# A change to a kernel

A Trainium2 kernel in Tile for eight cores. Each change is traced through the code before it is run; then its result is given, and at the end why.

## The inputs

From the reference program:

~~~python
kernel_name = 'mk_conv_preact_d1_conv_nchw128_fff1d3'
_drawn_inputs = setup_float32
def setup_float32(seed: int = 0):
    np.random.seed(seed)
    _w = jnp.asarray
    def _rec_inputs():
        import jax
        import jax.numpy as jnp
        _gk = jax.random.key(0)
        x = -0.0003972 + 0.9999 * jax.random.normal(jax.random.fold_in(_gk, 1), (64, 128, 64, 25), jnp.float32)
        return x
    x = _rec_inputs()
    def _L0_conv_setup():
        import jax, jax.numpy as jnp
        import numpy as np
        N_HEAD = 8
        key = jax.random.key(0)
        ks = jax.random.split(key, 5)
        N, C, T, V = (64, 128, 64, 25)
        x = jax.random.normal(ks[0], (N, C, T, V), dtype=jnp.float32)
        Wa = jax.random.normal(ks[1], (C, C), dtype=jnp.float32) * (1.0 / np.sqrt(C))
        ba = jax.random.normal(ks[2], (C,), dtype=jnp.float32) * 0.01
        Wp = jax.random.normal(ks[3], (C, C), dtype=jnp.float32) * (1.0 / np.sqrt(C))
        bp = jax.random.normal(ks[4], (C,), dtype=jnp.float32) * 0.01
        temp = jnp.ones((N_HEAD, 1), dtype=jnp.float32)
        denom_bias = jnp.zeros((N_HEAD, 1, 1), dtype=jnp.float32)
        return {'x': x, 'Wa': Wa, 'ba': ba, 'Wp': Wp, 'bp': bp, 'temp': temp, 'denom_bias': denom_bias}
    _L0_conv_all = _L0_conv_setup()
    _L0_conv_in = {k: v for k, v in _L0_conv_all.items() if k in ('Wa', 'ba', 'Wp', 'bp', 'temp', 'denom_bias', )}
    del _L0_conv_all
    return {
        "x": x,
        "L0_conv_Wa": _L0_conv_in["Wa"],
        "L0_conv_ba": _L0_conv_in["ba"],
        "L0_conv_Wp": _L0_conv_in["Wp"],
        "L0_conv_bp": _L0_conv_in["bp"],
        "L0_conv_temp": _L0_conv_in["temp"],
        "L0_conv_denom_bias": _L0_conv_in["denom_bias"],
    }
def setup_float32(seed=0):
    import zlib
    import numpy as np
    out = dict(_drawn_inputs(seed))
    spreads = {'L0_conv_temp': (1.0, 0.6), 'L0_conv_denom_bias': (0.0, 2.0)}
    factors = {'L0_conv_Wa': 25.622, 'L0_conv_ba': 200.0, 'L0_conv_Wp': 25.876, 'L0_conv_bp': 8.0}
    for name, (base, spread) in spreads.items():
        noise = np.random.default_rng([zlib.crc32(name.encode()), seed]).standard_normal(out[name].shape)
        drawn = base * np.exp(spread * noise) if base else spread * noise
        out[name] = jnp.asarray(drawn.astype(out[name].dtype))
    for name, factor in factors.items():
        out[name] = (out[name] * factor).astype(out[name].dtype)
    return out
def setup_inputs():
    return {k: jnp.asarray(v).astype(jnp.bfloat16) for k, v in setup_float32(0).items()}
~~~

## The kernel

This version passes the check below. Parts that the changes do not touch are left out, as marked.

~~~python
import numpy as np
import ml_dtypes
from concourse import mybir, bass
from concourse.libnrt import PhysicalAddress, get_dma_mask_from_physical, logical_to_physical_core_id
BF = mybir.dt.bfloat16
F32 = mybir.dt.float32
F16 = mybir.dt.float16
A = mybir.AluOpType
AF = mybir.ActivationFunctionType
AX = mybir.AxisListType.X
EPS_DEN = 1e-8
NB = 13
T = 1600
HALF = [(0, 6), (6, 13)]
LO = [0, 768]
LEN = [768, 832]
RING = 3
PERIOD = 232.9
CHOICE = dict(
    xn='20111000', sqA='22012110', evA='11010010', sqB='00221101', evB='11001000', cr='01000001', sq1='11010101',
    q='10010011', prA='11011000', prB='00000000', pr0='10101111', qT='00010000', cr2='11101110', yA='00001000',
    fA='01001000', gA='00000000', yB='01010000', fB='11110000', gB='00100100')
FIRST = dict(
    bn0=621.5, bn1=930.9, bn2=-96.4, bn3=337.2, f0=-10.9, f1=686.7, f2=-103.4, f3=550.2, f4=-628.1, xn=-22.6,
    WA=-548.5, wA=-244.0, sqA=73.4, TA=454.9, evA=-419.5, WB=-431.9, wB=-28.4, sqB=62.9, TB=84.0, evB=-41.4,
    triA=-249.9, sumA=-130.7, sumB=-177.5, split=-132.4, turn=220.9, cr=-145.3, carA=-21.5, triB=-196.9,
    carB=168.3, lnA=102.2, invA=327.9, mulA=657.0, lnB=5.4, invB=-563.0, mulB=215.3, lgA=393.8, lgB=-131.8,
    sq1=361.5, max0=-347.6, max1=180.6, max2=399.6, max3=22.3, e=-434.6, q=74.7, C=-55.7, d=173.9, lnd=8.1,
    prA=246.9, prB=102.1, pr0=442.3, q2=890.9, qt=400.3, qT=-182.2, triA2=-107.1, sumA2=88.0, sumB2=313.1,
    split2=-255.0, turn2=-147.0, cr2=-24.8, carA2=-263.4, triB2=-60.5, carB2=125.2, ldA=20.7, selA=334.9,
    rA=-461.2, yA=5.1, oA=-308.7, fA=-676.5, gA=-20.0, ldB=-189.3, selB=459.8, rB=-637.2, yB=192.3, oB=84.5,
    fB=396.3, gB=848.5, X=42.3, wait=344.4, N=-286.4, XA=247.3, XB=115.0)
LAG = 0.2
class Plan:
    def __init__(self, pools):
        self.jobs, self.names, self.pools = [], {}, dict(pools)
    def add(self, name, engine, time, after, run, take=None, give=None, at=0.0, rank=0.0):
        kind, s = name.rsplit(".", 1)
        options = engine if isinstance(engine, dict) else {engine: time}
        engine = list(options)[int(CHOICE.get(kind, "0" * 8)[int(s)])]
        job = dict(name=name, kind=kind, engine=engine, time=options[engine], run=run, take=take, options=options,
                   give=give, at=at, rank=rank, after=[self.names[a] for a in after if a in self.names], users=[])
        for a in job["after"]:
            a["users"].append(job)
        self.jobs.append(job)
        self.names[name] = job
    def order(self):
        tail = {}
        for job in reversed(self.jobs):
            tail[job["name"]] = job["time"] + max([tail[u["name"]] + LAG for u in job["users"]], default=0.0)
        key = lambda job: job["rank"] + FIRST.get(job["kind"], -tail[job["name"]])
        free = dict(self.pools)
        engine_free = {}
        left = list(self.jobs)
        done, now, placed, gives = {}, 0.0, [], []
        while left:
            for t, kind in [g for g in gives if g[0] <= now]:
                free[kind] += 1
            gives = [g for g in gives if g[0] > now]
            moved, next_time = False, float("inf")
            for job in sorted(left, key=key):
                if any(a["name"] not in done for a in job["after"]):
                    continue
                engine = job["engine"]
                ready = max([job["at"], engine_free.get(engine, 0.0)] + [
                    done[a["name"]][0] + (LAG if done[a["name"]][1] != engine else 0.06) for a in job["after"]])
                if ready > now + 1e-9:
                    next_time = min(next_time, ready)
                    continue
                if job["take"] and not free[job["take"]]:
                    continue
                if job["take"]:
                    free[job["take"]] -= 1
                end = now + job["time"]
                engine_free[engine] = end
                done[job["name"]] = (end, engine)
                if job["give"]:
                    gives.append((end + LAG, job["give"]))
                placed.append((now, job, engine))
                left.remove(job)
                moved = True
                break
            if not moved:
                next_time = min([next_time] + [g[0] for g in gives])
                assert next_time < float("inf"), [job["name"] for job in left[:9]]
                now = next_time
        return placed
def input_shard_spec():
    return {"x": (("core_a", "core_b", "hbm"), None, None, None)}
def blk_tokens(b):
    return (1472, 1600) if b == 12 else (128 * b, 128 * b + 128)
def const_bf16():
    i = np.arange(128)
    eye = np.eye(128)
    tri = (i[:, None] <= i[None, :]).astype(np.float32)
    late = (i[:, None] >= 64).astype(np.float32)
    head = (i[:, None] // 16 == np.arange(8)[None, :]).astype(np.float32)
    cols = [eye, tri, tri * late, np.ones((128, 128)), np.ones((128, 128)) * late, head]
    return np.concatenate(cols, axis=1).astype(ml_dtypes.bfloat16)
def const_carry():
    cm = np.zeros((128, T), np.float32)
    t = np.arange(T)
    for k in range(12):
        cm[k] = cm[32 + k] = t >= 128 * (k + 1)
    return cm.astype(ml_dtypes.bfloat16)
def const_select():
    m = np.zeros((NB + 1, 8, NB, 8, 16), np.float32)
    for b in range(NB):
        for h in range(8):
            m[b, h, b, h] = -1.0
            m[NB, h, b, h] = 1.0
    return m.reshape(112, NB * 128).astype(np.float16)
def const_f32():
    i = np.arange(128)
    eye = np.eye(128)
    avg = (i[:, None] // 4 == i[None, :] // 4) * 0.25
    return np.concatenate([eye, avg, np.ones((128, 128))], axis=1).astype(np.float32)
def kernel(tc, ins, outs):
    nc = tc.nc
    ctx = nc.allow_low_precision(reason="bf16 operands of fp32 accumulations")
    with ctx:
        _kernel(tc, nc, ins, outs)
def _kernel(tc, nc, ins, outs):
    V, S, G, PE = nc.vector, nc.scalar, nc.gpsimd, nc.tensor
# ... lines 125 to 130 left out
    with tc.sbuf_pool(name="const", bufs=1) as cp, \
# ... lines 132 to 136 left out
        xs = [cp.tile([128, T], BF, name=f"x{s}") for s in range(8)]
        land = [lp.tile([128, 7, T], BF, name=f"land{k}") for k in range(RING)]
        cb = cp.tile([128, 5 * 128 + 8], BF, name="cb")
        cf = cp.tile([128, 384], F32, name="cf")
        cm = cp.tile([128, T], BF, name="cm")
        sel = cp.tile([112, NB, 128], F16, name="sel")
        wa_n = cp.tile([128, 128], BF, name="wa_n")
        wp_n = cp.tile([128, 128], BF, name="wp_n")
        vec = cp.tile([128, 2], BF, name="vec")
        tmpb = cp.tile([128, 8], BF, name="tmpb")
# ... lines 147 to 159 left out
        eye, tri, tri12, ones, ones64 = (cb[:, 128 * k:128 * k + 128] for k in range(5))
        eyef, avgf, onesf = (cf[:, 128 * k:128 * k + 128] for k in range(3))
        waT = cp.tile([128, 128], BF, name="waT")
        wpT = cp.tile([128, 128], BF, name="wpT")
        tb = cp.tile([128, 8], BF, name="tb")
        bias = cp.tile([128, 2], F32, name="bias")
        t0 = smp.tile([128, 1024], BF, name="T", tag="s")
        PE.transpose(t0[:, 0:128], wa_n[:], eye)
        PE.transpose(t0[:, 128:256], wp_n[:], eye)
        V.tensor_copy(out=waT[:], in_=t0[:, 0:128])
        V.tensor_scalar(out=wpT[:], in0=t0[:, 128:256], scalar1=-1.0, scalar2=None, op0=A.mult)
        V.tensor_tensor(out=tb[:], in0=tmpb[:], in1=cb[:, 640:648], op=A.mult)
        V.tensor_copy(out=bias[:, 1:2], in_=vec[:, 1:2])
        s0 = smp.tile([128, 512], F32, name="sm", tag="s")
        PE.matmul(s0[:, 0:1], lhsT=waT[:], rhs=vec[:, 1:2], start=True, stop=True)
        V.tensor_tensor(out=bias[:, 0:1], in0=vec[:, 0:1], in1=s0[:, 0:1], op=A.subtract)
        crs = [cp.tile([128, 128], BF, name=f"cr{k}") for k in range(4)]
        hls = [cp.tile([128, 44], BF, name=f"hl{k}") for k in range(4)]
        for c in crs + hls:
            V.memset(c[:], 0.0)
        eyeh = cp.tile([128, 128], F16, name="eyeh")
        V.tensor_copy(out=eyeh[:], in_=eye)
        def copy(engine, out, in_):
            if engine == "act":
                S.activation(out=out, in_=in_, func=AF.Identity)
            else:
                V.tensor_copy(out=out, in_=in_)
        epsb = cp.tile([128, 1], F32, name="epsb")
        V.memset(epsb[:], 1e-5)
        tinyb = cp.tile([128, 1], F32, name="tinyb")
        V.memset(tinyb[:], 1e-18)
        mvs = cp.tile([128, 8, 2], F32, name="mvs")
        rs = cp.tile([128, 2, 8], F32, name="rs")
        qs = [cp.tile([128, NB + 1, 8], F32, name=f"q{k}") for k in range(3)]
        for q in qs:
            V.memset(q[:, NB], 0.0)
        SL = [slice(LO[h], LO[h] + LEN[h]) for h in range(2)]
        ENG = dict(dve=V, pool=G, act=S)
        plan = Plan(dict(big=3, s=2))
        def add_stats(s):
            t = {}
            for k in range(4):
                def run(engine, k=k):
                    if k == 0:
                        t["st"] = wp.tile([128, 4, 6], F32, name="st", bufs=3)
                    V.bn_stats(out=t["st"][:, k], in_=xs[s][:, 400 * k:400 * k + 400])
                    if k == 3:
                        V.bn_aggr(out=mvs[:, s], in_=t["st"][:])
                plan.add(f"bn{k}.{s}", "dve", 0.485 + 0.1 * (k == 3), [f"bn{k - 1}.{s}"] if k else [], run,
                         at=1.4 + 0.3 * k if s == 0 else 4.0 + 1.25 * s, rank=PERIOD * s)
        def add_norm(a, z):
            n = z - a
            mean, var = mvs[:, a:z, 0], mvs[:, a:z, 1]
            t = {}
            def f0(engine):
                m2 = t["m2"] = wp.tile([128, 6], F32, name="m2")
                V.tensor_tensor(out=m2[:, 0:n], in0=mean, in1=mean, op=A.mult)
                V.tensor_tensor(out=var, in0=var, in1=m2[:, 0:n], op=A.add)
            def f1(engine):
                p = t["p"] = smp.tile([128, 512], F32, name="avg", tag="s")
                PE.matmul(p[:, 0:2 * n], lhsT=avgf, rhs=mvs[:, a:z].rearrange("p s k -> p (s k)"),
                          start=True, stop=True)
            def f2(engine):
                m2, g = t["m2"], wp.tile([128, 6, 2], F32, name="g")
                t["g"] = g
                V.tensor_copy(out=g[:, 0:n].rearrange("p s k -> p (s k)"), in_=t["p"][:, 0:2 * n])
                V.tensor_tensor(out=m2[:, 0:n], in0=g[:, 0:n, 0], in1=g[:, 0:n, 0], op=A.mult)
                V.tensor_tensor(out=m2[:, 0:n], in0=g[:, 0:n, 1], in1=m2[:, 0:n], op=A.subtract)
            def f3(engine):
                m2 = t["m2"]
                S.activation(out=m2[:, 0:n], in_=m2[:, 0:n], func=AF.Ln, bias=epsb[:])
                S.activation(out=rs[:, 0, a:z], in_=m2[:, 0:n], func=AF.Exp, scale=-0.5)
            def f4(engine):
                m2, g = t["m2"], t["g"]
                V.tensor_tensor(out=m2[:, 0:n], in0=g[:, 0:n, 0], in1=rs[:, 0, a:z], op=A.mult)
                V.tensor_scalar(out=rs[:, 1, a:z], in0=m2[:, 0:n], scalar1=-1.0, scalar2=bias[:, 1:2],
                                op0=A.mult, op1=A.add)
            last = [f"bn3.{s}" for s in range(a, z)]
            r = PERIOD * a
            plan.add(f"f0.{a}", "dve", 0.33, last, f0, rank=r)
            plan.add(f"f1.{a}", "pe", 0.1, [f"f0.{a}"], f1, take="s", rank=r)
            plan.add(f"f2.{a}", "dve", 0.46, [f"f1.{a}"], f2, give="s", rank=r)
            plan.add(f"f3.{a}", "act", 0.43, [f"f2.{a}"], f3, rank=r)
            for s in range(a, z):
                plan.add(f"f4.{s}", "dve", 0.33 if s == a else 0.001, [f"f3.{a}"], f4 if s == a else lambda engine: None,
                         rank=r)
        def add_sample(s):
            t = {}
            r = PERIOD * s
            b_of = [range(*HALF[h]) for h in range(2)]
            def add(name, engine, time, after, run, **kw):
                plan.add(f"{name}.{s}", engine, time, [a if "." in a else f"{a}.{s}" for a in after], run, rank=r, **kw)
            def before(k, *names):
                return [f"{n}.{s - k}" for n in names]
            def pad(p):
                return [p[:, c0:min(c0 + 512, 1024)] for c0 in (0, 512)]
            def xn(engine):
                t["xn"] = wp.tile([128, T], BF, name="xn", bufs=5)
# ... lines 258 to 261 left out
                    ENG[engine].tensor_scalar(out=t["xn"][:], in0=xs[s][:], scalar1=rs[:, 0, s:s + 1],
                                              scalar2=rs[:, 1, s:s + 1], op0=A.mult, op1=A.add)
            add("xn", dict(pool=1.65, dve=0.65, act=1.6), 0, ["f4"] + before(5, "oA", "oB"), xn)
            def wmat(h):
                def run(engine):
                    p = t["w", h] = bigp.tile([128, 1024], F32, name="big")
                    for c0 in range(0, LEN[h], 512):
                        n = min(512, LEN[h] - c0)
                        a = LO[h] + c0
                        PE.matmul(p[:, c0:c0 + n], lhsT=waT[:], rhs=t["xn"][:, a:a + n], start=True, stop=True)
                return run
            def wout(h):
                def run(engine):
                    if "w" not in t:
                        t["w"] = wp.tile([128, T], BF, name="w", bufs=4)
                    S.activation(out=t["w"][:, SL[h]], in_=t["w", h][:, 0:LEN[h]], func=AF.Identity, bias=bias[:, 0:1])
                return run
            def square(h):
                def run(engine):
                    if "sq" not in t:
                        t["sq"] = wp.tile([128, T], BF, name="sq", bufs=3)
                    w = t["w"][:, SL[h]]
                    if engine == "act":
                        S.activation(out=t["sq"][:, SL[h]], in_=w, func=AF.Square)
                    else:
                        ENG[engine].tensor_tensor(out=t["sq"][:, SL[h]], in0=w, in1=w, op=A.mult)
                return run
            def transposes(h):
                def run(engine):
                    tp = t["T", h] = smp.tile([128, 1024], BF, name="T", tag="s")
                    for b in b_of[h]:
                        a, z = blk_tokens(b)
                        c0 = 128 * (b - HALF[h][0])
                        PE.transpose(tp[:, c0:c0 + 128], t["sq"][:, a:z], eye)
                return run
            def evacuate(h):
                def run(engine):
                    if "sqT" not in t:
                        t["sqT"] = wp.tile([128, NB, 128], BF, name="sqT")
                    b0, b1 = HALF[h]
                    src = t["T", h][:, 0:128 * (b1 - b0)].rearrange("p (b c) -> p b c", c=128)
                    copy(engine, t["sqT"][:, b0:b1], src)
                return run
            for h, H in enumerate("AB"):
                add("W" + H, "pe", 0.42, ["xn"], wmat(h), take="big")
                add("w" + H, "act", (0.79, 0.84)[h], ["W" + H] + before(4, "yA", "yB"), wout(h), give="big")
                add("sq" + H, dict(pool=(1.6, 1.72)[h], dve=(0.47, 0.5)[h], act=(0.84, 0.9)[h]), 0, ["w" + H] + before(3, "mulA", "mulB"),
                    square(h))
                add("T" + H, "pe", 0.44, ["sq" + H], transposes(h), take="s")
                add("ev" + H, dict(dve=(0.47, 0.53)[h], act=(0.69, 0.8)[h]), 0, ["T" + H] + before(2, "triA", "sumB", "triB", "sq1"),
                    evacuate(h), give="s")
            def first_half(key):
                def run(engine):
                    p = t[key, 0] = bigp.tile([128, 1024], F32, name="big")
                    for b in b_of[0]:
                        PE.matmul(p[:, 128 * b:128 * b + 128], lhsT=t[key][:, b], rhs=tri, start=b % 4 == 0, stop=False,
                                  skip_group_check=True)
                return run
            def sums(key, h):
                def run(engine):
                    for b in range(6 * h, 6 * h + 6):
                        PE.matmul(t[key, 0][:, 1008 + b:1009 + b], lhsT=t[key][:, b], rhs=ones[:, 0:1], start=False,
                                  stop=False, skip_group_check=True)
                return run
            def split(key, hl):
                def run(engine):
                    sums = t[key, 0][:, 1008:1020]
                    V.tensor_copy(out=hl[:, 0:12], in_=sums)
                    V.tensor_tensor(out=hl[:, 32:44], in0=sums, in1=hl[:, 0:12], op=A.subtract)
                return run
            def turn_sums(key, hl):
                def run(engine):
                    PE.matmul(t[key, 0][0:44, 768:896], lhsT=hl[:], rhs=eye, start=False, stop=False,
                              skip_group_check=True)
                return run
            def copy_sums(key, cr):
                def run(engine):
                    copy(engine, cr[0:44, :], t[key, 0][0:44, 768:896])
                return run
            def second_half(key):
                def run(engine):
                    p = t[key, 1] = bigp.tile([128, 1024], F32, name="big")
                    for b in b_of[1]:
                        c0 = 128 * (b - 6)
                        w = 64 if b == 12 else 128
                        m = tri12[:, 64:128] if b == 12 else tri
                        PE.matmul(p[:, c0:c0 + w], lhsT=t[key][:, b], rhs=m, start=c0 % 512 == 0, stop=False,
                                  skip_group_check=True)
                return run
            def carry(key, cr, h):
                def run(engine):
                    for c0 in range(0, LEN[h], 512):
                        w = min(512, LEN[h] - c0)
                        PE.matmul(t[key, h][:, c0:c0 + w], lhsT=cr[:], rhs=cm[:, LO[h] + c0:LO[h] + c0 + w],
                                  start=False, stop=True, skip_group_check=True)
                return run
            def add_cumsum(key, u, k, inA, inB):
                add("triA" + u, "pe", 0.4, inA, first_half(key), take="big")
                add("sumA" + u, "pe", 0.16, ["triA" + u], sums(key, 0))
                add("sumB" + u, "pe", 0.16, ["sumA" + u] + inB, sums(key, 1))
                add("split" + u, "dve", 0.3, ["sumB" + u] + before(2, "turn" + u), split(key, hls[k]))
                add("turn" + u, "pe", 0.12, ["split" + u], turn_sums(key, hls[k]))
                add("cr" + u, dict(dve=0.2, act=0.17), 0, ["turn" + u] + before(2, "carA" + u, "carB" + u),
                    copy_sums(key, crs[k]))
                add("carA" + u, "pe", 0.4, ["cr" + u], carry(key, crs[k], 0))
                add("triB" + u, "pe", 0.45, inB, second_half(key), take="big")
                add("carB" + u, "pe", 0.43, ["cr" + u, "triB" + u], carry(key, crs[k], 1))
            add_cumsum("sqT", "", 2 * (s % 2), ["evA"], ["evB"])
            def log(h):
                def run(engine):
                    t["l", h] = wp.tile([128, 832], F32, name="l")
                    S.activation(out=t["l", h][:, 0:LEN[h]], in_=t["sqT", h][:, 0:LEN[h]], func=AF.Ln, bias=tinyb[:])
                return run
            def inverse(h):
                def run(engine):
                    if "ratio" not in t:
                        t["ratio"] = wp.tile([128, T], BF, name="ratio")
                    S.activation(out=t["ratio"][:, SL[h]], in_=t["l", h][:, 0:LEN[h]], func=AF.Exp, scale=-1.0)
                return run
            def ratio(h):
                def run(engine):
                    x = t["ratio"][:, SL[h]]
                    V.tensor_scalar(out=x, in0=x, scalar1=1e12, scalar2=None, op0=A.min)
                    V.tensor_tensor(out=x, in0=x, in1=t["sq"][:, SL[h]], op=A.mult)
                return run
            def logits(h):
                def run(engine):
                    if h == 0:
                        t["sm"] = smp.tile([128, 512], F32, name="sm", tag="s")
                    for b in b_of[h]:
                        a, z = blk_tokens(b)
                        PE.matmul(t["sm"][:, 8 * b:8 * b + 8], lhsT=t["ratio"][:, a:z], rhs=tb[:], start=b == 0,
                                  stop=False, skip_group_check=True)
                return run
            for h, H in enumerate("AB"):
                add("ln" + H, "act", 0.84, ["car" + H], log(h), give="big")
                add("inv" + H, "act", 0.79, ["ln" + H] + before(2, "lgA", "lgB"), inverse(h))
                add("mul" + H, "dve", (0.87, 0.92)[h], ["inv" + H], ratio(h))
            add("lgA", "pe", 0.15, ["mulA", "mulB"], logits(0), take="s")
            add("lgB", "pe", 0.18, ["lgA"], logits(1))
            def plus1(engine):
                t["sq1"] = wp.tile([128, NB, 128], BF, name="sq1")
                ENG[engine].tensor_scalar(out=t["sq1"][:].rearrange("p b c -> p (b c)"),
                                          in0=t["sqT"][:].rearrange("p b c -> p (b c)"),
                                          scalar1=1.0, scalar2=1.0, op0=A.mult, op1=A.add)
            add("sq1", dict(dve=0.5, pool=1.7), 0, ["evA", "evB"] + before(2, "prA", "prB"), plus1)
            def max0(engine):
                t["mx"] = wp.tile([128, 8], BF, name="mx")
                V.tensor_reduce(out=t["mx"][:], in_=t["sm"][:, 0:104].rearrange("p (b h) -> p h b", h=8), axis=AX, op=A.max)
            def max1(engine):
                PE.matmul(t["sm"][0:8, 256:384], lhsT=t["mx"][:], rhs=eye, start=False, stop=False,
                          skip_group_check=True)
            def max2(engine):
                m8 = wp.tile([8, 1], F32, name="m8")
                t["dg"] = wp.tile([8, 8], BF, name="dg")
                V.tensor_reduce(out=m8[:], in_=t["sm"][0:8, 256:384], axis=AX, op=A.max)
                V.tensor_scalar(out=t["dg"][:], in0=eye[0:8, 0:8], scalar1=m8[:], scalar2=-1.0, op0=A.mult, op1=A.mult)
            def max3(engine):
                PE.matmul(t["sm"][:, 0:104].rearrange("p (b h) -> p b h", h=8), lhsT=ones[0:8, :],
                          rhs=t["dg"][:].unsqueeze(1).to_broadcast([8, NB, 8]), start=False, stop=True,
                          skip_group_check=True)
            def expo(engine):
                t["e"] = wp.tile([128, NB, 8], BF, name="e", bufs=3)
                S.activation(out=t["e"][:].rearrange("p b h -> p (b h)"), in_=t["sm"][:, 0:104], func=AF.Exp)
            def copy_q(engine):
                copy(engine, qs[s % 3][:, 0:NB].rearrange("p b h -> p (b h)"), t["sm"][:, 0:104])
            def total_e(engine):
                p = t["C"] = smp.tile([128, 512], F32, name="C", tag="s")
# ... lines 430 to 436 left out
            def denominators(engine):
                c = t["C"][:, 0:112].rearrange("p (b h) -> p b h", h=8)
                t["ez"] = wp.tile([128, 8], F32, name="ez")
                t["d"] = wp.tile([128, 14, 8], F32, name="d")
                V.tensor_scalar(out=t["ez"][:], in0=c[:, 13], scalar1=EPS_DEN, scalar2=None, op0=A.mult)
                V.tensor_tensor(out=t["d"][:], in0=c, in1=t["ez"][:].unsqueeze(1).to_broadcast([128, 14, 8]), op=A.add)
            def log_d(engine):
                S.activation(out=t["d"][:], in_=t["d"][:], func=AF.Ln)
            add("max0", "dve", 0.18, ["lgB"], max0)
            add("max1", "pe", 0.12, ["max0"], max1)
            add("max2", "dve", 0.46, ["max1"], max2)
            add("max3", "pe", 0.06, ["max2"], max3)
            add("e", "act", 0.16, ["max3"] + before(3, "prA", "prB"), expo)
            add("q", dict(dve=0.18, act=0.2), 0, ["max3", "e"] + before(3, "qt"), copy_q, give="s")
            add("C", "pe", 0.69, ["e"], total_e, take="s")
            add("d", "dve", 0.39, ["C"], denominators, give="s")
            add("lnd", "act", 0.19, ["d"], log_d)
            def products(h):
                def run(engine):
                    if "pr" not in t:
                        t["pr"] = wp.tile([128, NB, 128], BF, name="pr")
                    b0, b1 = HALF[h]
                    n = 8 * (b1 - b0)
                    e = t["e"][:, b0:b1].rearrange("p b h -> p (b h)").unsqueeze(2).to_broadcast([128, n, 16])
                    ENG[engine].tensor_tensor(out=t["pr"][:, b0:b1].rearrange("p b (h d) -> p (b h) d", d=16),
                                              in0=t["sq1"][:, b0:b1].rearrange("p b (h d) -> p (b h) d", d=16),
                                              in1=e, op=A.mult)
                return run
            def plus_eps(engine):
                first = t["pr"][0:1, 0].rearrange("p (h d) -> p h d", d=16)
                ENG[engine].tensor_tensor(out=first, in0=first,
                                          in1=t["ez"][0:1].unsqueeze(2).to_broadcast([1, 8, 16]), op=A.add)
            add("prA", dict(pool=1.42, dve=0.87), 0, ["e", "sq1"] + before(2, "triA2", "triB2", "sumB2"), products(0))
            add("prB", dict(pool=1.64, dve=1.0), 0, ["prA"], products(1))
            add("pr0", dict(pool=0.35, dve=0.2), 0, ["prA", "d"], plus_eps)
            def exponent(engine):
                t["q2"] = wp.tile([128, NB + 1, 8], F16, name="q2")
                V.scalar_tensor_tensor(out=t["q2"][:], in0=qs[s % 3][:], scalar=-1000.0, in1=t["d"][:], op0=A.max,
                                       op1=A.add)
            def turn_q(engine):
                t["qt"] = smp.tile([128, 512], F32, name="qt", tag="s")
                PE.matmul(t["qt"][0:112, 0:128], lhsT=t["q2"][:].rearrange("p b h -> p (b h)"), rhs=eyeh[:], start=True,
                          stop=True)
            def copy_qT(engine):
                t["qT"] = wp.tile([112, 128], F16, name="qT")
                copy(engine, t["qT"][:], t["qt"][0:112, 0:128])
# ... lines 483 to 486 left out
            def log_den(h):
                def run(engine):
                    p = t["pr", h][:, 0:LEN[h]]
                    S.activation(out=p, in_=p, func=AF.Ln)
                return run
            def select(h):
                def run(engine):
                    for b in b_of[h]:
                        c0 = 128 * (b - HALF[h][0])
                        n = 64 if b == 12 else 128
                        PE.matmul(t["pr", h][:, c0:c0 + n], lhsT=sel[:, b], rhs=t["qT"][:, 128 - n:128], start=False,
                                  stop=True, skip_group_check=True)
                return run
            def weight(h):
                def run(engine):
                    t["r", h] = wp.tile([128, 832], BF, name="r2")
                    S.activation(out=t["r", h][:, 0:LEN[h]], in_=t["pr", h][:, 0:LEN[h]], func=AF.Exp, scale=-1.0)
                return run
            def value(h):
                def run(engine):
                    if "y" not in t:
                        t["y"] = wp.tile([128, T], BF, name="y")
                    ENG[engine].tensor_tensor(out=t["y"][:, SL[h]], in0=t["r", h][:, 0:LEN[h]], in1=t["w"][:, SL[h]], op=A.mult)
                return run
            def project(h):
                def run(engine):
                    o = t["o", h] = bigp.tile([128, 1024], F32, name="big")
                    for c0 in range(0, LEN[h], 512):
                        n = min(512, LEN[h] - c0)
                        a = LO[h] + c0
                        PE.matmul(o[:, c0:c0 + n], lhsT=eye, rhs=t["xn"][:, a:a + n], start=True, stop=False)
                        PE.matmul(o[:, c0:c0 + n], lhsT=wpT[:], rhs=t["y"][:, a:a + n], start=False, stop=True)
                return run
            def final(h):
                def run(engine):
                    if engine == "act":
                        t["o2", h] = wp.tile([128, 832], BF, name="o2")
                        S.activation(out=t["o2", h][:, 0:LEN[h]], in_=t["o", h][:, 0:LEN[h]], func=AF.Relu)
                    else:
                        V.scalar_tensor_tensor(out=xs[s][:, SL[h]], in0=t["o", h][:, 0:LEN[h]], scalar=0.0,
                                               in1=xs[s][:, SL[h]], op0=A.max, op1=A.add)
                return run
            def residual(h):
                def run(engine):
                    if ("o2", h) in t:
                        x = xs[s][:, SL[h]]
                        ENG[engine].tensor_tensor(out=x, in0=t["o2", h][:, 0:LEN[h]], in1=x, op=A.add)
# ... lines 534 to 548 left out
        def send(cc, s, h):
# ... lines 550 to 553 left out
            for arm in tc.SwitchCoreId([mybir.EngineType.Pool, mybir.EngineType.SP], n=128):
# ... lines 555 to 570 left out
                else:
                    if s >= RING and not h:
                        cc.wait_inc(free[s - RING], count(0, rank), acquire_for_writing=[place[:, rank - 1]],
                                    block_collective=True)
                    cc.remote_dma(place[:, rank - 1, cols], xs[s][:, cols], remote_sem=sems[rank - 1],
# ... lines 576 to 588 left out
~~~

## The check

Each version is built for the chip and then run in the instruction-level simulator with its race detector on. The run must end, and the outputs must be finite and agree with the reference within bounds. A version can fail by a data race, a semaphore race, a deadlock, NaN or inf, wrong values, a read of memory that it has not written, or a refusal by the build. The simulator fills memory that was never written with NaN and refuses most reads of bytes that still belong to an earlier tile. Tile gives a tile its slot at its first write; tiles of one tag take their slots in the order in which the code first writes them, while other ready work may be reordered; a deadlock over slots is found when the kernel is built.

## Change 1, to the kernel above

~~~diff
--- before.py
+++ after.py
@@ -15,40 +15,65 @@
 LO = [0, 768]
 LEN = [768, 832]
 RING = 3
-PERIOD = 232.9
 CHOICE = dict(
-    xn='20111000', sqA='22012110', evA='11010010', sqB='00221101', evB='11001000', cr='01000001', sq1='11010101',
-    q='10010011', prA='11011000', prB='00000000', pr0='10101111', qT='00010000', cr2='11101110', yA='00001000',
-    fA='01001000', gA='00000000', yB='01010000', fB='11110000', gB='00100100')
-FIRST = dict(
-    bn0=621.5, bn1=930.9, bn2=-96.4, bn3=337.2, f0=-10.9, f1=686.7, f2=-103.4, f3=550.2, f4=-628.1, xn=-22.6,
-    WA=-548.5, wA=-244.0, sqA=73.4, TA=454.9, evA=-419.5, WB=-431.9, wB=-28.4, sqB=62.9, TB=84.0, evB=-41.4,
-    triA=-249.9, sumA=-130.7, sumB=-177.5, split=-132.4, turn=220.9, cr=-145.3, carA=-21.5, triB=-196.9,
-    carB=168.3, lnA=102.2, invA=327.9, mulA=657.0, lnB=5.4, invB=-563.0, mulB=215.3, lgA=393.8, lgB=-131.8,
-    sq1=361.5, max0=-347.6, max1=180.6, max2=399.6, max3=22.3, e=-434.6, q=74.7, C=-55.7, d=173.9, lnd=8.1,
-    prA=246.9, prB=102.1, pr0=442.3, q2=890.9, qt=400.3, qT=-182.2, triA2=-107.1, sumA2=88.0, sumB2=313.1,
-    split2=-255.0, turn2=-147.0, cr2=-24.8, carA2=-263.4, triB2=-60.5, carB2=125.2, ldA=20.7, selA=334.9,
-    rA=-461.2, yA=5.1, oA=-308.7, fA=-676.5, gA=-20.0, ldB=-189.3, selB=459.8, rB=-637.2, yB=192.3, oB=84.5,
-    fB=396.3, gB=848.5, X=42.3, wait=344.4, N=-286.4, XA=247.3, XB=115.0)
+    xn='10101011', sqA='12120112', evA='11110000', sqB='10000011', evB='11000000', sumA='11000000',
+    sumB='11100001', cr='11001110', q='10000101', s1A='10000111', s1B='11111111', prA='00100110', prB='00000000',
+    pr0='10011101', qT='00110000', sumA2='00000010', sumB2='00010000', cr2='01111101', yA='10001100',
+    fA='01000000', gA='00001001', yB='00010000', fB='01000100', gB='10010000')
+PLACE = dict(
+    bn0=(0, 8, 15, 27, 31, 37, 56, 63), bn1=(1, 9, 19, 35, 58, 52, 59, 85), bn2=(2, 11, 39, 42, 61, 83, 76, 94),
+    bn3=(3, 13, 46, 50, 71, 92, 78, 100), f0={0: 4, 1: 18, 2: 106}, f1={0: 5, 1: 20, 2: 110},
+    f2={0: 6, 1: 23, 2: 114}, f3={0: 7, 1: 26, 2: 122}, f4=(10, 30, 127, 129, 130, 132, 131, 133),
+    xn=(12, 33, 134, 135, 140, 228, 255, 356), WA=(14, 55, 141, 153, 167, 297, 399, 436),
+    WB=(16, 44, 144, 185, 162, 254, 358, 411), wA=(17, 68, 147, 156, 177, 314, 405, 442),
+    wB=(21, 49, 151, 191, 172, 274, 363, 418), sqA=(22, 75, 152, 166, 215, 322, 410, 449),
+    TA=(24, 80, 157, 182, 230, 326, 417, 455), sqB=(25, 54, 158, 203, 196, 281, 370, 425),
+    evA=(28, 82, 161, 186, 235, 331, 420, 471), TB=(29, 62, 169, 218, 204, 296, 375, 431),
+    evB=(32, 66, 174, 222, 209, 299, 384, 438), triA=(34, 87, 173, 208, 259, 360, 429, 494),
+    sumA=(36, 93, 176, 212, 267, 369, 432, 496), triB=(38, 69, 179, 234, 262, 365, 423, 468),
+    sumB=(40, 73, 183, 237, 266, 368, 430, 474), s1A=(41, 90, 164, 195, 282, 335, 424, 477),
+    turn=(43, 95, 188, 241, 271, 374, 435, 501), cr=(45, 96, 190, 243, 272, 378, 439, 504),
+    s1B=(47, 70, 223, 238, 273, 328, 392, 456), carA=(48, 99, 197, 245, 276, 379, 441, 506),
+    carB=(51, 102, 194, 247, 279, 383, 459, 511), lnA=(53, 103, 200, 249, 280, 385, 445, 510),
+    lnB=(57, 108, 198, 253, 288, 388, 461, 519), invA=(60, 115, 211, 268, 293, 393, 454, 515),
+    invB=(64, 119, 206, 261, 300, 400, 466, 526), mulA=(65, 120, 219, 277, 303, 402, 463, 523),
+    mulB=(67, 124, 213, 269, 310, 406, 478, 531), lgA=(72, 136, 224, 284, 315, 412, 482, 534),
+    lgB=(74, 138, 226, 287, 319, 414, 483, 536), max0=(77, 143, 229, 290, 323, 416, 485, 538),
+    max1=(79, 146, 233, 291, 338, 422, 487, 539), max2=(81, 150, 240, 295, 345, 427, 490, 542),
+    max3=(84, 154, 244, 301, 352, 434, 492, 544), e=(86, 165, 246, 305, 362, 437, 495, 546),
+    q=(88, 170, 251, 309, 367, 440, 499, 549), prA=(89, 168, 252, 307, 372, 443, 500, 550),
+    C=(91, 175, 256, 308, 366, 444, 502, 553), d=(97, 180, 260, 313, 373, 448, 507, 558),
+    prB=(98, 181, 257, 316, 380, 447, 505, 554), lnd=(101, 184, 264, 330, 376, 453, 513, 561),
+    pr0=(104, 193, 265, 318, 387, 450, 514, 559), q2=(105, 187, 275, 334, 382, 467, 517, 563),
+    triA2=(107, 202, 289, 321, 390, 465, 522, 564), qt=(109, 189, 278, 340, 389, 472, 524, 566),
+    sumA2=(111, 205, 292, 325, 397, 469, 525, 567), triB2=(112, 199, 283, 329, 394, 460, 516, 562),
+    qT=(113, 192, 285, 342, 395, 475, 527, 568), sumB2=(116, 201, 286, 333, 401, 470, 520, 565),
+    turn2=(117, 207, 294, 337, 403, 473, 528, 569), cr2=(118, 210, 298, 341, 404, 476, 529, 570),
+    carB2=(121, 214, 304, 343, 408, 479, 530, 572), carA2=(123, 216, 302, 346, 407, 480, 532, 571),
+    ldB=(125, 217, 311, 347, 413, 481, 533, 574), ldA=(126, 220, 306, 349, 409, 484, 535, 573),
+    selB=(128, 221, 317, 350, 419, 486, 537, 577), rB=(137, 225, 324, 353, 426, 488, 540, 578),
+    selA=(139, 227, 312, 354, 415, 489, 541, 575), rA=(142, 231, 320, 359, 421, 491, 543, 576),
+    yB=(145, 232, 336, 361, 433, 493, 545, 581), oB=(148, 236, 348, 386, 446, 498, 547, 582),
+    yA=(149, 239, 327, 364, 428, 497, 548, 579), fB=(155, 242, 351, 391, 452, 503, 552, 584),
+    oA=(159, 250, 332, 371, 451, 508, 551, 580), gB=(160, 248, 355, 396, 458, 509, 556, 587),
+    fA=(163, 258, 339, 377, 457, 512, 555, 583), gA=(171, 263, 344, 381, 462, 518, 557, 585),
+    X={0: 178, 1: 270, 2: 357, 3: 398, 4: 464, 5: 521, 6: 560}, XA={7: 586}, XB={7: 588})
 LAG = 0.2
 class Plan:
     def __init__(self, pools):
         self.jobs, self.names, self.pools = [], {}, dict(pools)
-    def add(self, name, engine, time, after, run, take=None, give=None, at=0.0, rank=0.0):
+    def add(self, name, engine, time, after, run, take=None, give=None, at=0.0):
         kind, s = name.rsplit(".", 1)
         options = engine if isinstance(engine, dict) else {engine: time}
         engine = list(options)[int(CHOICE.get(kind, "0" * 8)[int(s)])]
-        job = dict(name=name, kind=kind, engine=engine, time=options[engine], run=run, take=take, options=options,
-                   give=give, at=at, rank=rank, after=[self.names[a] for a in after if a in self.names], users=[])
+        job = dict(name=name, kind=kind, engine=engine, time=options[engine], run=run, take=(take or "").split(), options=options,
+                   give=(give or "").split(), at=at, after=[self.names[a] for a in after if a in self.names], users=[])
         for a in job["after"]:
             a["users"].append(job)
         self.jobs.append(job)
         self.names[name] = job
     def order(self):
-        tail = {}
-        for job in reversed(self.jobs):
-            tail[job["name"]] = job["time"] + max([tail[u["name"]] + LAG for u in job["users"]], default=0.0)
-        key = lambda job: job["rank"] + FIRST.get(job["kind"], -tail[job["name"]])
+        key = lambda job: PLACE[job["kind"]][int(job["name"].rsplit(".", 1)[1])]
         free = dict(self.pools)
         engine_free = {}
         left = list(self.jobs)
@@ -67,15 +92,14 @@
                 if ready > now + 1e-9:
                     next_time = min(next_time, ready)
                     continue
-                if job["take"] and not free[job["take"]]:
+                if not all(free[kind] for kind in job["take"]):
                     continue
-                if job["take"]:
-                    free[job["take"]] -= 1
+                for kind in job["take"]:
+                    free[kind] -= 1
                 end = now + job["time"]
                 engine_free[engine] = end
                 done[job["name"]] = (end, engine)
-                if job["give"]:
-                    gives.append((end + LAG, job["give"]))
+                gives += [(end + LAG, kind) for kind in job["give"]]
                 placed.append((now, job, engine))
                 left.remove(job)
                 moved = True
@@ -101,7 +125,7 @@
     cm = np.zeros((128, T), np.float32)
     t = np.arange(T)
     for k in range(12):
-        cm[k] = cm[32 + k] = t >= 128 * (k + 1)
+        cm[k] = t >= 128 * (k + 1)
     return cm.astype(ml_dtypes.bfloat16)
 def const_select():
     m = np.zeros((NB + 1, 8, NB, 8, 16), np.float32)
@@ -174,8 +198,8 @@
         PE.matmul(s0[:, 0:1], lhsT=waT[:], rhs=vec[:, 1:2], start=True, stop=True)
         V.tensor_tensor(out=bias[:, 0:1], in0=vec[:, 0:1], in1=s0[:, 0:1], op=A.subtract)
         crs = [cp.tile([128, 128], BF, name=f"cr{k}") for k in range(4)]
-        hls = [cp.tile([128, 44], BF, name=f"hl{k}") for k in range(4)]
-        for c in crs + hls:
+        tots = [cp.tile([128, 12], BF, name=f"tot{k}") for k in range(4)]
+        for c in crs:
             V.memset(c[:], 0.0)
         eyeh = cp.tile([128, 128], F16, name="eyeh")
         V.tensor_copy(out=eyeh[:], in_=eye)
@@ -195,7 +219,7 @@
             V.memset(q[:, NB], 0.0)
         SL = [slice(LO[h], LO[h] + LEN[h]) for h in range(2)]
         ENG = dict(dve=V, pool=G, act=S)
-        plan = Plan(dict(big=3, s=2))
+        plan = Plan(dict(big=3, s=2, open=1))
         def add_stats(s):
             t = {}
             for k in range(4):
@@ -206,7 +230,7 @@
                     if k == 3:
                         V.bn_aggr(out=mvs[:, s], in_=t["st"][:])
                 plan.add(f"bn{k}.{s}", "dve", 0.485 + 0.1 * (k == 3), [f"bn{k - 1}.{s}"] if k else [], run,
-                         at=1.4 + 0.3 * k if s == 0 else 4.0 + 1.25 * s, rank=PERIOD * s)
+                         at=1.4 + 0.3 * k if s == 0 else 4.0 + 1.25 * s)
         def add_norm(a, z):
             n = z - a
             mean, var = mvs[:, a:z, 0], mvs[:, a:z, 1]
@@ -235,20 +259,17 @@
                 V.tensor_scalar(out=rs[:, 1, a:z], in0=m2[:, 0:n], scalar1=-1.0, scalar2=bias[:, 1:2],
                                 op0=A.mult, op1=A.add)
             last = [f"bn3.{s}" for s in range(a, z)]
-            r = PERIOD * a
-            plan.add(f"f0.{a}", "dve", 0.33, last, f0, rank=r)
-            plan.add(f"f1.{a}", "pe", 0.1, [f"f0.{a}"], f1, take="s", rank=r)
-            plan.add(f"f2.{a}", "dve", 0.46, [f"f1.{a}"], f2, give="s", rank=r)
-            plan.add(f"f3.{a}", "act", 0.43, [f"f2.{a}"], f3, rank=r)
+            plan.add(f"f0.{a}", "dve", 0.33, last, f0)
+            plan.add(f"f1.{a}", "pe", 0.1, [f"f0.{a}"], f1, take="s")
+            plan.add(f"f2.{a}", "dve", 0.46, [f"f1.{a}"], f2, give="s")
+            plan.add(f"f3.{a}", "act", 0.43, [f"f2.{a}"], f3)
             for s in range(a, z):
-                plan.add(f"f4.{s}", "dve", 0.33 if s == a else 0.001, [f"f3.{a}"], f4 if s == a else lambda engine: None,
-                         rank=r)
+                plan.add(f"f4.{s}", "dve", 0.33 if s == a else 0.001, [f"f3.{a}"], f4 if s == a else lambda engine: None)
         def add_sample(s):
             t = {}
-            r = PERIOD * s
             b_of = [range(*HALF[h]) for h in range(2)]
             def add(name, engine, time, after, run, **kw):
-                plan.add(f"{name}.{s}", engine, time, [a if "." in a else f"{a}.{s}" for a in after], run, rank=r, **kw)
+                plan.add(f"{name}.{s}", engine, time, [a if "." in a else f"{a}.{s}" for a in after], run, **kw)
             def before(k, *names):
                 return [f"{n}.{s - k}" for n in names]
             def pad(p):
@@ -297,7 +318,7 @@
             def evacuate(h):
                 def run(engine):
                     if "sqT" not in t:
-                        t["sqT"] = wp.tile([128, NB, 128], BF, name="sqT")
+                        t["sqT"] = wp.tile([128, NB, 128], BF, name="sqT", bufs=3)
                     b0, b1 = HALF[h]
                     src = t["T", h][:, 0:128 * (b1 - b0)].rearrange("p (b c) -> p b c", c=128)
                     copy(engine, t["sqT"][:, b0:b1], src)
@@ -307,8 +328,8 @@
                 add("w" + H, "act", (0.79, 0.84)[h], ["W" + H] + before(4, "yA", "yB"), wout(h), give="big")
                 add("sq" + H, dict(pool=(1.6, 1.72)[h], dve=(0.47, 0.5)[h], act=(0.84, 0.9)[h]), 0, ["w" + H] + before(3, "mulA", "mulB"),
                     square(h))
-                add("T" + H, "pe", 0.44, ["sq" + H], transposes(h), take="s")
-                add("ev" + H, dict(dve=(0.47, 0.53)[h], act=(0.69, 0.8)[h]), 0, ["T" + H] + before(2, "triA", "sumB", "triB", "sq1"),
+                add("T" + H, "pe", 0.44, ["sq" + H] + before(3, "triA", "triB", "prA", "prB"), transposes(h), take="s")
+                add("ev" + H, dict(dve=(0.47, 0.53)[h], act=(0.69, 0.8)[h]), 0, ["T" + H] + before(3, "triA", "triB", "prA", "prB"),
                     evacuate(h), give="s")
             def first_half(key):
                 def run(engine):
@@ -317,26 +338,20 @@
                         PE.matmul(p[:, 128 * b:128 * b + 128], lhsT=t[key][:, b], rhs=tri, start=b % 4 == 0, stop=False,
                                   skip_group_check=True)
                 return run
-            def sums(key, h):
-                def run(engine):
-                    for b in range(6 * h, 6 * h + 6):
-                        PE.matmul(t[key, 0][:, 1008 + b:1009 + b], lhsT=t[key][:, b], rhs=ones[:, 0:1], start=False,
-                                  stop=False, skip_group_check=True)
-                return run
-            def split(key, hl):
-                def run(engine):
-                    sums = t[key, 0][:, 1008:1020]
-                    V.tensor_copy(out=hl[:, 0:12], in_=sums)
-                    V.tensor_tensor(out=hl[:, 32:44], in0=sums, in1=hl[:, 0:12], op=A.subtract)
-                return run
-            def turn_sums(key, hl):
-                def run(engine):
-                    PE.matmul(t[key, 0][0:44, 768:896], lhsT=hl[:], rhs=eye, start=False, stop=False,
+            def sums(key, tot, h):
+                def run(engine):
+                    n = (6, 6)[h]
+                    src = t[key, h][:, 0:128 * n].rearrange("p (b t) -> p b t", t=128)[:, :, 127]
+                    copy(engine, tot[:, 6 * h:6 * h + n], src)
+                return run
+            def turn_sums(key, tot):
+                def run(engine):
+                    PE.matmul(t[key, 0][0:12, 768:896], lhsT=tot[:], rhs=eye, start=False, stop=False,
                               skip_group_check=True)
                 return run
             def copy_sums(key, cr):
                 def run(engine):
-                    copy(engine, cr[0:44, :], t[key, 0][0:44, 768:896])
+                    copy(engine, cr[0:12, :], t[key, 0][0:12, 768:896])
                 return run
             def second_half(key):
                 def run(engine):
@@ -356,16 +371,16 @@
                                   start=False, stop=True, skip_group_check=True)
                 return run
             def add_cumsum(key, u, k, inA, inB):
-                add("triA" + u, "pe", 0.4, inA, first_half(key), take="big")
-                add("sumA" + u, "pe", 0.16, ["triA" + u], sums(key, 0))
-                add("sumB" + u, "pe", 0.16, ["sumA" + u] + inB, sums(key, 1))
-                add("split" + u, "dve", 0.3, ["sumB" + u] + before(2, "turn" + u), split(key, hls[k]))
-                add("turn" + u, "pe", 0.12, ["split" + u], turn_sums(key, hls[k]))
+                small = dict(dve=0.08, act=0.17)
+                add("triA" + u, "pe", 0.4, inA, first_half(key), take="big open")
+                add("sumA" + u, small, 0, ["triA" + u] + before(2, "turn" + u), sums(key, tots[k], 0))
+                add("triB" + u, "pe", 0.45, inB, second_half(key), take="big", give="open")
+                add("sumB" + u, small, 0, ["triB" + u] + before(2, "turn" + u), sums(key, tots[k], 1))
+                add("turn" + u, "pe", 0.12, ["sumA" + u, "sumB" + u], turn_sums(key, tots[k]))
                 add("cr" + u, dict(dve=0.2, act=0.17), 0, ["turn" + u] + before(2, "carA" + u, "carB" + u),
                     copy_sums(key, crs[k]))
                 add("carA" + u, "pe", 0.4, ["cr" + u], carry(key, crs[k], 0))
-                add("triB" + u, "pe", 0.45, inB, second_half(key), take="big")
-                add("carB" + u, "pe", 0.43, ["cr" + u, "triB" + u], carry(key, crs[k], 1))
+                add("carB" + u, "pe", 0.43, ["cr" + u], carry(key, crs[k], 1))
             add_cumsum("sqT", "", 2 * (s % 2), ["evA"], ["evB"])
             def log(h):
                 def run(engine):
@@ -399,12 +414,6 @@
                 add("mul" + H, "dve", (0.87, 0.92)[h], ["inv" + H], ratio(h))
             add("lgA", "pe", 0.15, ["mulA", "mulB"], logits(0), take="s")
             add("lgB", "pe", 0.18, ["lgA"], logits(1))
-            def plus1(engine):
-                t["sq1"] = wp.tile([128, NB, 128], BF, name="sq1")
-                ENG[engine].tensor_scalar(out=t["sq1"][:].rearrange("p b c -> p (b c)"),
-                                          in0=t["sqT"][:].rearrange("p b c -> p (b c)"),
-                                          scalar1=1.0, scalar2=1.0, op0=A.mult, op1=A.add)
-            add("sq1", dict(dve=0.5, pool=1.7), 0, ["evA", "evB"] + before(2, "prA", "prB"), plus1)
             def max0(engine):
                 t["mx"] = wp.tile([128, 8], BF, name="mx")
                 V.tensor_reduce(out=t["mx"][:], in_=t["sm"][:, 0:104].rearrange("p (b h) -> p h b", h=8), axis=AX, op=A.max)
@@ -451,6 +460,16 @@
             add("C", "pe", 0.69, ["e"], total_e, take="s")
             add("d", "dve", 0.39, ["C"], denominators, give="s")
             add("lnd", "act", 0.19, ["d"], log_d)
+            def plus1(h):
+                def run(engine):
+                    if plan.names[f"pr{'AB'[h]}.{s}"]["engine"] == "pool":
+                        if "sq1" not in t:
+                            t["sq1"] = wp.tile([128, NB, 128], BF, name="sq1")
+                        b0, b1 = HALF[h]
+                        ENG[engine].tensor_scalar(out=t["sq1"][:, b0:b1].rearrange("p b c -> p (b c)"),
+                                                  in0=t["sqT"][:, b0:b1].rearrange("p b c -> p (b c)"),
+                                                  scalar1=1.0, scalar2=1.0, op0=A.mult, op1=A.add)
+                return run
             def products(h):
                 def run(engine):
                     if "pr" not in t:
@@ -458,15 +477,24 @@
                     b0, b1 = HALF[h]
                     n = 8 * (b1 - b0)
                     e = t["e"][:, b0:b1].rearrange("p b h -> p (b h)").unsqueeze(2).to_broadcast([128, n, 16])
-                    ENG[engine].tensor_tensor(out=t["pr"][:, b0:b1].rearrange("p b (h d) -> p (b h) d", d=16),
-                                              in0=t["sq1"][:, b0:b1].rearrange("p b (h d) -> p (b h) d", d=16),
-                                              in1=e, op=A.mult)
+                    out = t["pr"][:, b0:b1].rearrange("p b (h d) -> p (b h) d", d=16)
+                    if engine == "pool":
+                        G.tensor_tensor(out=out, in0=t["sq1"][:, b0:b1].rearrange("p b (h d) -> p (b h) d", d=16),
+                                        in1=e, op=A.mult)
+                    else:
+                        V.scalar_tensor_tensor(out=out, in0=t["sqT"][:, b0:b1].rearrange("p b (h d) -> p (b h) d", d=16),
+                                               scalar=1.0, in1=e, op0=A.add, op1=A.mult)
                 return run
             def plus_eps(engine):
                 first = t["pr"][0:1, 0].rearrange("p (h d) -> p h d", d=16)
                 ENG[engine].tensor_tensor(out=first, in0=first,
                                           in1=t["ez"][0:1].unsqueeze(2).to_broadcast([1, 8, 16]), op=A.add)
-            add("prA", dict(pool=1.42, dve=0.87), 0, ["e", "sq1"] + before(2, "triA2", "triB2", "sumB2"), products(0))
+            engine = {H: ("pool", "dve")[int(CHOICE["pr" + H][s])] for H in "AB"}
+            for h, H in enumerate("AB"):
+                on = engine[H] == "pool"
+                add("s1" + H, dict(dve=0.27 * on, pool=(0.72, 0.83)[h] * on), 0, ["ev" + H] + before(2, "prA", "prB"),
+                    plus1(h))
+            add("prA", dict(pool=1.42, dve=0.87), 0, ["e", "s1A", "s1B"] + before(2, "triA2", "triB2"), products(0))
             add("prB", dict(pool=1.64, dve=1.0), 0, ["prA"], products(1))
             add("pr0", dict(pool=0.35, dve=0.2), 0, ["prA", "d"], plus_eps)
             def exponent(engine):
~~~

### Trace

1. The diff, in order:
 - `FIRST`/`PERIOD` give way to `PLACE`, with new `CHOICE` strings.
 - `Plan.add` loses `rank`; `take`/`give` become lists; `order` counts several tokens.
 - `const_carry` drops rows 32+k.
 - `hls` becomes `tots`, four [128, 12] BF tiles.
 - The pools gain `open=1`.
 - `sqT` gets `bufs=3`, and the waits of `T` and `ev` move to distance 3.
 - Matmul sums and the hi/lo split go; `sums` copies column 127 from PSUM; `turn` writes 12 rows.
 - `add_cumsum` makes `turn` wait for both halves.
 - `plus1` is split into `s1A`/`s1B`, a no-op where `products` runs on dve, which then reads `sqT`.

2. Does every job find a key in `PLACE[job["kind"]][int(...)]`? The old lookup had a default; this one does not. `FIRST` named `wait` and `N`, which are absent now. Counting `PLACE`: 71 kinds with eight entries give 568, f0 to f3 with three each give 12, and X, XA and XB give 9, in all 589. The values run from 0 to 588, the index set of a complete 589-job order, which leaves no place for `wait` or `N`. f0 to f3 have keys 0, 1, 2, and `m2` is 6 wide, which fits norms starting at 0, 1 and 2. The lines that add X are left out. Every printed kind is covered.

3. `CHOICE` digits must be legal option indices. `sumA` has options dve, act and digits 0/1. `s1A` has dve, pool and digits 0/1. `sqA` has three options and digits up to 2. `prB='00000000'` is always pool. `prA='00100110'` is dve for samples 2, 5, 6. No index exceeds its dict.

4. Is column 127 really the block sum? `first_half` computes out[c, t] = sum over i of block[i, c]·tri[i, t], with tri = 1 for i ≤ t. At t = 127 every i counts. For h = 0, `src` takes columns 127, 255, ..., 767, blocks 0 to 5, into `tot[:, 0:6]`. For h = 1 the tile starts at block 6, so the same columns are blocks 6 to 11, into `tot[:, 6:12]`. Block 12, at 768:832, is not needed because `cm` has rows 0 to 11 only. All 12 columns of `tot` are written before `turn`, which waits for `sumA` and `sumB`.

5. Written-bits for `turn`: it writes [0:12, 768:896], `start=False`, in the second bank of `t[key, 0]`. In that bank b = 4 starts at column 512 with `start=True`, which clears the whole 2 KiB bank over all four quadrants, and b = 5 reaches column 767. So columns 768 to 895 have clear bits and are overwritten rather than added to, as the Trainium skill's PSUM page states. The old sums at 1008 are no longer needed. `carA` stops at column 767. `copy_sums` reads exactly the 12 rows written.

6. Rows of `crs`: all four are memset to 0, then rows 0:12 are rewritten each use. `cm` starts as zeros and keeps rows 0 to 11. For block b = 6 (t = 768), rows k ≤ 5 are 1, adding blocks 0 to 5; for t = 1599, rows 0 to 11 are all 1, and block 12 contributes only its late half. A [128]-row contraction therefore sees no unwritten bytes.

7. Precision: the low part of each total is gone, so each is rounded once to bf16, at most about 2^-8 relative. The transpose through `eye` and the `cr` copy add nothing, as a bf16 value survives them. All totals are positive, so the cumulative sum is off by at most about 0.4%. It enters `ratio`, itself bf16, and `r`, also stored as BF; later tokens have small ratios, so logits move little. Tokens in block 0 get no carry. The error is of the size of roundings already present.

8. Is `cr` or `carB` unordered after the removed wait on `triB`? `carB` waits on `cr`, which waits on `turn`, then `sumB`, then `triB`. The reuse of `tots[k]` is held by `before(2, "turn" + u)` and by Tile's own dependencies. For `sqT`, k = 0 or 2 alternates by sample. The call for `pr` is left out.

9. Can the PSUM slots now lock? `triA` holds a big slot until `lnA`, which needs `turn`, hence `triB`, hence another big slot. Two chains holding a `triA` each, plus one more holder, would be dangerous. `take="big open"` admits one `triA` at a time, and `triB` gives `open` back only after it has its slot. A third slot held by W or o is released by `w` or `f`, whose needs the plan simulates. The plan places a job only when its predecessors are done and tokens are present; it asserts if no job can be placed and none can become ready later. Sample 0: triA 34, sumA 36, triB 38, sumB 40, turn 43, cr 45, carA 48, carB 51. The complete 589-place order fits a schedule that already ran through.

10. `s` slots: `T` takes one and `ev` gives it back. `ev.s` now waits for pr of s−3, and `T.s` carries the same wait, so no s slot is held while waiting for that. `sm` is given at `q`, which needs `e`, not `C`; no circle there.

11. `sqT` with three slots: sample 3's first `ev` reuses sample 0's slot, whose last reader may now be the dve `prA`. `before(3, "triA", "triB", "prA", "prB")` covers it; `sums` reads PSUM, not `sqT`; `s1` precedes `pr`. The slot release therefore lies before the new first write in program order.

12. `sq1` for sample 2: `prA` is dve, so `s1A` does nothing; `s1B` creates the tile and writes blocks 6:13; `prB` on pool reads only 6:13. For sample 0 both halves are written and both are read. `prA` waits for both, and `prB` for `prA`. Nothing unwritten is read.

13. The new dve product: (`sqT` + 1.0)·e with `scalar_tensor_tensor`, both inputs in SBUF from partition 0, shapes [128, 48, 16] against a broadcast. That equals the old `sq1`·e. `sums` reads one PSUM input on dve or act and writes BF to SBUF; both engines may do that.

14. Space: `sqT` grows by 13·128·2 = 3328 bytes per partition. Counting the visible tiles at two slots by default gives roughly 197,000 bytes against about 212,900 usable, so the growth is covered, though some pools are unseen.

15. Weighing: no certain fault appears. The riskiest new dependence is `turn` needing `triB` while `triA` holds a slot; `take="big open"` closes it. Remaining risk lies in the unseen X additions and in the bound on values. The forecast is a pass.

Verdict before the run: it passes the check (chance of passing: 86 in 100).

### Result

The version deadlocked.

~~~text
concourse.bass_interp.DeadlockException: Deadlock detected!
Tile st_282 (needed by I-283, InstBNStats from kernel.py::229) is waiting for a slot of tag 'st' (without tag= or offset=, a tile's tag is its name) of pool 'work' (bufs=3); all of that tag's slots are held by st_224, st_254, st_268.
If the tiles on a line above must be live at the same time, raise bufs= for their tag or give some of them another tag.
Core 0, ins I-292, InstBNStats from kernel.py::229 deadlocked waiting for instruction I-283, InstBNStats from kernel.py::229 to start in instruction I-292
Core 0, ins I-296, InstBNStats from kernel.py::229 deadlocked waiting for instruction I-292, InstBNStats from kernel.py::229 to start in instruction I-296
Core 0, ins I-303, InstBNStatsAggregate from kernel.py::231 deadlocked waiting for instruction I-302, InstBNStats from kernel.py::229 to complete in instruction I-303
Core 0, ins I-303, InstBNStatsAggregate from kernel.py::231 deadlocked waiting for instruction I-292, InstBNStats from kernel.py::229 to complete in instruction I-303
Core 0, ins I-309, InstBNStats from kernel.py::229 deadlocked waiting for instruction I-303, InstBNStatsAggregate from kernel.py::231 to start in instruction I-309
Core 0, ins I-313, InstBNStats from kernel.py::229 deadlocked waiting for instruction I-310, InstBNStatsAggregate from kernel.py::231 to start in instruction I-313
Core 0, ins I-322, InstBNStats from kernel.py::229 deadlocked waiting for instruction I-3
~~~

## Trying a fix

The message, cut at its end, says that I-283 needs st_282 while st_224, st_254 and st_268 hold all three slots; the aggregate I-303 waits for I-292, which waits for I-283 to start. A sample's `st` lives from `bn0` to the `bn_aggr` in `bn3`. By `PLACE`, samples 2, 3 and 4 open at 15, 27 and 31, and sample 5 at 37, before `bn3.2` at 46. The releasing aggregates thus queue behind the blocked write on the Vector engine. Samples 4 to 7 again make four at 63. The new `PLACE` set this off; `Plan` holds no token for `st`. With this `PLACE`, a repair through `bufs` needs at least four slots. Eight, one per sample, keeps `PLACE` and suits any order. The other printed work tags stay within their slots, supposing a default of two.

~~~diff
--- before.py
+++ after.py
@@ -226,5 +226,5 @@
                 def run(engine, k=k):
                     if k == 0:
-                        t["st"] = wp.tile([128, 4, 6], F32, name="st", bufs=3)
+                        t["st"] = wp.tile([128, 4, 6], F32, name="st", bufs=8)
                     V.bn_stats(out=t["st"][:, k], in_=xs[s][:, 400 * k:400 * k + 400])
                     if k == 3:
~~~

Eight samples open eight `st` tiles in all, so no first write can wait for a slot. Each slot is 96 bytes per partition, so five more cost 480 bytes, small beside the roughly 16,000 bytes that step 14 leaves. The places of `sq1`, `ratio`, `pr`, `l`, `xn`, `w`, `sq` and `sqT` were compared with their last uses and show no further excess. The left-out lines and the bf16 totals remain the risk; a pass is likely. Chance of passing: 86 in 100.

The patched version passed the check.

The run confirms that more `st` slots clear the deadlock and that no second fault hid behind it for the check; it was not run on a chip. It does not test four slots, the count that `PLACE` calls for. The patch cures the fault and gives up 480 bytes per partition, no overlap and no part of the change. Another place is `PLACE`: `bn0.5` behind `bn3.2`, `bn0.7` behind `bn3.4`.

## Why change 1 failed

A slot comes free only after its tile's last use, and VectorE's queue is a strict FIFO by the Trainium skill's PSUM page. `tc.manual_schedule` lists the Vector engine here and so keeps that queue in the written order; a first write must therefore not stand in it ahead of the use that frees its slot. Before the change, `PERIOD * s` ranked `bn1.s` (930.9), the highest key of a sample's four, ahead of `bn0` of sample s+2 (621.5 + 465.8 = 1087.3). Among ready jobs, a sample was thus carried on before the next but one was opened.

On a chip. The build stops while the instructions are being ordered, so no program exists and nothing reaches a chip.

The trace in hindsight. No step visited the `st` tag. Step 2 used the place numbers only to count keys, and step 9 closed with "The complete 589-place order fits a schedule that already ran through". That was assumed. `order` counts only `big`, `s` and `open`, and no job waits for an earlier sample's `st`, so its running to the end shows nothing about that tag, and nothing printed showed that the order had run with `bufs=3`.

Steps 9 to 11 checked the slots of `big`, `s` and `sqT`; the other tags with an explicit `bufs` were not run through the new order. The rows `bn0=(0, 8, 15, 27, 31, 37, 56, 63)` and `bn3=(3, 13, 46, 50, ...)` were enough to find the fault before the run. Step 15's "no certain fault appears" follows from that gap.

Three smaller slips did not decide the result. Step 1 says that the waits of `T` move to distance 3, but `T` had no wait on an earlier sample before the change. Step 11 says that the last reader of sample 0's `sqT` may be the dve `prA`, but `prA='00100110'` puts sample 0's `prA` on pool, where it reads `sq1`; the dve reader occurs in samples 2, 5 and 6, and sample 5's wait covers the one in sample 2. Step 13 says that the new dve product equals the old `sq1`·e, but `sq1` is a BF tile: the old path rounded `sqT` + 1 to bf16 before the product, and the new one does not.

To carry over. When a change replaces the order in which jobs are issued, count for each tag whose tile lives across several jobs how many first writes precede the oldest tile's last use, and compare it with `bufs`. An excess write only waits, unless the use that would free its slot stands behind it in the same queue, where the order is kept as written as `tc.manual_schedule` does here, or depends on it in another way; then it deadlocks. A planner that counts only some pools proves nothing about a tag that neither its counts nor its waits cover.
